# A change to a kernel

A Trainium2 kernel in Tile for eight cores. Each change is traced through the code before it is run; then its result is given, and at the end why.

## The inputs

From the reference program:

~~~python
kernel_name = 'mk_xattn_seq_d2_seqx_r4_44d6f7'
~~~

The reference program's inputs, by name, type and shape, before any split over the cores:

~~~text
x: bfloat16 [2, 512, 320]
ctx_768: bfloat16 [2, 1024, 192]
L0_xattn_Wq: bfloat16 [320, 320]
L0_xattn_Wk: bfloat16 [192, 320]
L0_xattn_Wv: bfloat16 [192, 320]
L0_xattn_Wq_ca: bfloat16 [4, 320]
L0_xattn_Wk_ca: bfloat16 [192, 320]
L0_xattn_Wv_ca: bfloat16 [192, 320]
L0_xattn_Wout: bfloat16 [320, 320]
L0_xattn_b_out: bfloat16 [320]
L1_xattn_n1_g: bfloat16 [320]
L1_xattn_n1_b: bfloat16 [320]
L1_xattn_q1: bfloat16 [320, 320]
L1_xattn_k1: bfloat16 [320, 320]
L1_xattn_v1: bfloat16 [320, 320]
L1_xattn_o1_w: bfloat16 [320, 320]
L1_xattn_o1_b: bfloat16 [320]
L1_xattn_n2_g: bfloat16 [320]
L1_xattn_n2_b: bfloat16 [320]
L1_xattn_q2: bfloat16 [320, 320]
L1_xattn_k2: bfloat16 [192, 320]
L1_xattn_v2: bfloat16 [192, 320]
L1_xattn_o2_w: bfloat16 [320, 320]
L1_xattn_o2_b: bfloat16 [320]
L1_xattn_n3_g: bfloat16 [320]
L1_xattn_n3_b: bfloat16 [320]
L1_xattn_ff_w1: bfloat16 [320, 2560]
L1_xattn_ff_b1: bfloat16 [2560]
L1_xattn_ff_w2: bfloat16 [1280, 320]
L1_xattn_ff_b2: bfloat16 [320]
~~~

## The kernel

This version passes the check below. Lines that stand in the diff are not repeated here, as marked.

~~~python
import numpy as np
import ml_dtypes
from concourse import bass, mybir
from concourse.kernels.custom_comms.operand import DstId, remote_transfer
from concourse.libnrt import (
    PhysicalAddress,
    get_dma_mask_from_physical,
    logical_to_physical_core_id,
)
BF = mybir.dt.bfloat16
F32 = mybir.dt.float32
ACT = mybir.ActivationFunctionType
ALU = mybir.AluOpType
POOL = mybir.EngineType.Pool
EPS = 1e-5
CW = 51
def input_shard_spec():
    return {}
def _phys(node4):
    return [logical_to_physical_core_id(lg, node4, trn_type="TRN2") for lg in range(128)]
def _bf(a):
    return np.ascontiguousarray(np.asarray(a, np.float32).astype(ml_dtypes.bfloat16))
def _ap(base, *dims):
    return bass.AP(base.tensor, base.offset, [base.ap[0], *[list(d) for d in dims]])
def kernel(tc, ins, outs):
    nc = tc.nc
    out = outs[0]
    V, A, PE, G, SP = nc.vector, nc.scalar, nc.tensor, nc.gpsimd, nc.sync
    I = {k: v for k, v in ins.items()}
    W0 = lambda n: I["L0_xattn_" + n]
    W1 = lambda n: I["L1_xattn_" + n]
    idx = np.linspace(0, 191, 512).astype(np.int64)
    gat = np.zeros((4, CW, 128), np.float32)
    for q in range(4):
        for r in range(128):
            gat[q, idx[128 * q + r] - 47 * q, r] = 1.0
    msk = np.zeros((128, 4), np.float32)
    for p in range(128):
        msk[p, (p // 16) % 4] = 1.0
    c_gat = nc.inline_tensor(_bf(gat.reshape(4 * CW, 128)), "c_gat")
    c_id = nc.inline_tensor(_bf(np.eye(128)), "c_id")
    msk2 = np.zeros((128, 6), np.float32)
    msk2[:, 0:4] = msk
    for p in range(80):
        msk2[p, 4 + p // 40] = 1.0
    c_msk = nc.inline_tensor(_bf(msk2), "c_msk")
    pid = SP.partition_id()
    batch = pid // 4
    quad = pid % 4
    from contextlib import ExitStack
    with ExitStack() as st:
        wp = st.enter_context(tc.sbuf_pool(name="wp", bufs=1))
        kp = st.enter_context(tc.sbuf_pool(name="kp", bufs=2))
        pp = st.enter_context(tc.sbuf_pool(name="pp", bufs=4))
        psS = st.enter_context(tc.psum_pool(name="psS", bufs=2))
        psO = st.enter_context(tc.psum_pool(name="psO", bufs=2))
        psM = st.enter_context(tc.psum_pool(name="psM", bufs=2))
        def wt(name, shape, dt=BF):
# ... lines 59 to 117 stand in the diff
        SP.dma_start(out=w1[64:65, 2, :], in_=W1("ff_b1")[:].unsqueeze(0))
# ... lines 119 to 134 stand in the diff
        G.memset(cva[:, :, 40:41], 1.0)
        vs = [wt("vs%d" % h, [64, 10, 33]) for h in range(2)]
        ks = [wt("ks%d" % h, [128, 64, 3]) for h in range(2)]
# ... lines 138 to 154 stand in the diff
        def peers(arm, dests, per):
            ph = _phys(arm.node_id_4 & 1)
            lg = arm.logical % 128
            base = lg - lg % 8
            me = ph[lg]
            taken, res = 0, []
            for d in dests:
                pd = ph[base + d]
                free = get_dma_mask_from_physical(me, pd) & ~taken
                es = [e for e in range(16) if free >> e & 1][:per]
                assert len(es) == per
                m = sum(1 << e for e in es)
                taken |= m
# ... lines 168 to 188 stand in the diff
                [(dst, m)] = peers(arm, [0], 8)
                cc.remote_dma_fused([
                    remote_transfer(dst_ids=[dst], dma_engine_mask=m, remote_sem=cc.sems[2 + h].sem,
                                    src=ypay[h][:], dst=ybuf[64 * h : 64 * h + 64, r, :])
                ])
                if r == 0:
                    cc.wait_inc(cc.sems[2 + h], 64, acquire=[ybuf[:]])
        def M(shape, dt=F32, name="M"):
            return psM.tile(shape, dt, name="M")
        def dup(base, n, step=160, cnt=64):
            return _ap(base, (step, 2), (1, cnt))
# ... lines 200 to 237 stand in the diff
            for c in range(4):
                PE.transpose(ps[:, c * 128 : (c + 1) * 128], xb[:, c, 80 * t : 80 * t + 80], ident[:])
            if t % 2 == 0:
                A.copy(out=xbT[:, t, :], in_=ps[:])
            else:
                V.tensor_copy(out=xbT[:, t, :], in_=ps[:])
        ps = M([80, 4, CW])
        for t in range(4):
# ... lines 246 to 251 stand in the diff
            S = psS.tile([128, 2, 512], F32, name="S")
            for c in range(2):
                for t in range(4):
                    mm(S[:, c, t * 2 * CW : (t + 1) * 2 * CW], xbT[:, t, (2 * g + c) * 128 : (2 * g + c + 1) * 128],
                       qc[:, t].rearrange("p i q -> p (i q)"), True, True)
            P = pp.tile([128, 2, 8 * CW], BF, name="Pc")
            A.activation(P[:], S[:, :, 0 : 8 * CW], ACT.Exp, scale=S40)
            for c in range(2):
                for hd in range(8):
# ... lines 261 to 316 stand in the diff
            if extra is not None:
                mm(ps[:], extra[0], extra[1], False, False)
            for c, n in KC:
                mm(ps[:], OT[0:n, c, :], w[0:n, c, :], False, c == 2)
            x = wt("%s%d" % (name, h), [64, 320], F32)
            V.tensor_tensor(out=x[:], in0=ps[:], in1=resid, op=ALU.add)
            return x
        def lnorm(x, s, h):
            bs = kp.tile([64, 6], F32, name="bs")
            V.bn_stats(out=bs[:], in_=x[:])
            ag = kp.tile([64, 2], F32, name="ag")
            V.bn_aggr(out=ag[:], in_=bs[:])
            ve = kp.tile([64, 1], F32, name="ve")
            V.tensor_scalar(out=ve[:], in0=ag[:, 1:2], scalar1=EPS, scalar2=None, op0=ALU.add)
            rs = kp.tile([64, 1], F32, name="rs")
            G.tensor_tensor(out=rs[:], in0=ve[:], in1=nhalf[:], op=ALU.pow)
            z = kp.tile([64, 320], BF, name="z")
            V.tensor_scalar(out=z[:], in0=x[:], scalar1=ag[:, 0:1], scalar2=rs[:], op0=ALU.subtract, op1=ALU.mult)
            ps = M([128, 3, 64], BF)
            for c, n in KC:
                PE.transpose(ps[0:n, c, :], z[:, c * 128 : c * 128 + n], ident[0:64, 0:64])
            for c, n in KC:
# ... lines 339 to 359 stand in the diff
            for u in range(2):
                for j in range(2):
                    mm(S[:, j, u * 256 : (u + 1) * 256], kfn(64 * j, u),
                       qb[64 * j : 64 * j + 64, u].rearrange("p s q -> p (s q)"), True, True)
            P = pp.tile([128, 2, 512], BF, name="P")
            A.activation(P[:], S[:], ACT.Exp, scale=0.25)
            for j in range(2):
                for u in range(2):
                    for s in range(2):
                        o = u * 256 + s * 128
                        p = 4 * u + 2 * j + s
                        mm(O[:, p, :], P[:, j, o : o + 128], vfn(p), first and j == 0 and u == 0 and s == 0, last,
# ... lines 372 to 399 stand in the diff
            for c, n in KC:
                PE.transpose(ps[0:n, c, 0:CW], hs[:, c * 128 : c * 128 + n], ident[0:CW, 0:CW])
            V.tensor_copy(out=t[:, 0:2, :], in_=ps[:, 0:2, 0:CW])
# ... lines 403 to 410 stand in the diff
                mm(ps[:, t, :], wq[0:n, c, 80 * t : 80 * t + 80], caT[0:n, c, :], c == 0, c == 2)
        q2c = bd("q2c", ps[:], CW)
        k2cT = wt("k2cT", [80, 4, 4])
        tok = [_ap(ctxT[:, k, 4 * 128 + 127 : 4 * 128 + 128], (128, 4)) for k in range(2)]
        ps = M([80, 4, 4])
        for t in range(4):
            for k in range(2):
                mm(ps[:, t, :], wkca[:, k, 80 * t : 80 * t + 80], tok[k], k == 0, k == 1)
        V.tensor_copy(out=k2cT[:], in_=ps[:])
        ps = M([4, 320])
        for k in range(2):
            mm(ps[:], tok[k], wvca[:, k, :], k == 0, k == 1)
        V.tensor_copy(out=cva[:, :, 0:40], in_=ps[:].rearrange("p (h d) -> p h d", h=8))
        S = psS.tile([128, 2, 512], F32, name="S")
        for t in range(4):
            mm(S[0:4, 0, t * 2 * CW : (t + 1) * 2 * CW], k2cT[:, t, :], q2c[:, t].rearrange("p i q -> p (i q)"), True, True)
        P2 = wt("P2", [4, 8 * CW])
        A.activation(P2[:], S[0:4, 0, 0 : 8 * CW], ACT.Exp, scale=S40)
        O2 = psM.tile([CW, 8, 41], F32, name="M")
        for hd in range(8):
            mm(O2[:, hd, :], P2[:, hd * CW : (hd + 1) * CW], cva[:, hd, :], hd == 0, True, skip_group_check=True)
        ca2T = caTr(norm_ca(O2, "cahs2"), "ca2T")
        ps = M([CW, 320])
        for c, n in KC:
# ... lines 435 to 451 stand in the diff
            V.tensor_copy(out=vs[h][:, :, 0:32], in_=ps[:].rearrange("p (t d) -> p t d", t=10))
            send_kv(h)
# ... lines 454 to 480 stand in the diff
            l1_tail(O1[qh], QB1[qh], [kself(kh, c) for c in range(2)], [vself(kh, c) for c in range(2)], last)
        selfpart(0, 0, True, False)
        selfpart(1, 0, True, False)
        selfpart(0, 1, False, True)
        def chainB(h):
            OT = o_norm(O1[h], 10, 16, h)
            x2 = o_proj(OT, o1, o1b, None, X1[h][:], "x2", h)
            hs = lnorm(x2, 1, h)
            return x2, qbd(qkT(q2, hs))
        X2, QB2 = [None, None], [None, None]
        X2[0], QB2[0] = chainB(0)
        selfpart(1, 1, False, True)
# ... lines 493 to 502 stand in the diff
                for c in range(4 * g, 4 * g + 4):
                    l1_main(O, QB2[h], kx(c), vx(c), c == 0, False)
                cs = range(4 * g, 4 * g + 4)
                l1_tail(O, QB2[h], [kx(c) for c in cs], [vx(c) for c in cs], g == 1)
            return O
        def chainC(h, O):
            OT = o_norm(O, 10, 16, h)
            x3 = o_proj(OT, o2, o2b, None, X2[h][:], "x3", h)
            hs = lnorm(x3, 2, h)
            return x3, hs
        def ffproj(hs, off):
            ps = psS.tile([128, 2, 512], F32, name="S")
            f = ps[:].rearrange("p a b -> p (a b)")
            for u in range(10):
                for c, n in ((0, 128), (1, 128), (2, 65)):
                    mm(f[:, u * 64 : (u + 1) * 64], w1[0:n, c, off + u * 128 : off + (u + 1) * 128], hs[0:n, c, :], c == 0, c == 2)
            return f
        Oc = cross(0)
        x3, hs3 = chainC(0, Oc)
        X3, H3 = [x3, None], [hs3, None]
        Oc = cross(1)
        X3[1], H3[1] = chainC(1, Oc)
        for h in range(2):
            fg = ffproj(H3[h], 1280)
            ge = kp.tile([128, 640], BF, name="ge")
            A.activation(ge[:], fg[:, 0:640], ACT.Gelu)
            fa = ffproj(H3[h], 0)
            pr = kp.tile([128, 640], BF, name="pr")
            V.tensor_tensor(out=pr[:], in0=fa[:, 0:640], in1=ge[:], op=ALU.mult)
            ps = M([64, 320])
            mm(ps[:], ones[0:1, :], fb2[:], True, False)
            for u in range(10):
                mm(ps[:], pr[:, u * 64 : (u + 1) * 64], w2[:, u, :], False, u == 9)
            V.tensor_tensor(out=ypay[h][:, 0:320], in0=ps[:], in1=X3[h][:], op=ALU.add)
            send_y(h)
            SP.dma_start(out=out[:].flatten_outer_dims().rearrange("(r a p) f -> a p r f", r=8, a=2)[h],
                         in_=ybuf[64 * h : 64 * h + 64, :, 0:320])
        cc.wait_inc(cc.sems[4], passed.remote_sem_inc(), acquire=[ybuf[:]])
~~~

## The check

Each version is built for the chip and then run in the instruction-level simulator with its race detector on. The run must end, and the outputs must be finite and agree with the reference within bounds. A version can fail by a data race, a semaphore race, a deadlock, NaN or inf, wrong values, a read of memory that it has not written, or a refusal by the build. The simulator fills memory that was never written with NaN and refuses most reads of bytes that still belong to an earlier tile. Tile gives a tile its slot at its first write; tiles of one tag take their slots in the order in which the code first writes them, while other ready work may be reordered; a deadlock over slots is found when the kernel is built.

## Change 1, to the kernel above

~~~diff
--- before.py
+++ after.py
@@ -59,59 +59,66 @@
             return wp.tile(shape, dt, name=name)
         xf = I["x"][:].flatten_outer_dims()
         cf = I["ctx_768"][:].flatten_outer_dims()
+        ident = wt("ident", [128, 128])
+        A.dma_start(out=ident[:], in_=c_id[:, :])
+        apid = A.partition_id()
+        aquad = apid % 4
+        xb = wt("xb", [128, 4, 320])
+        SP.dma_start(out=xb[:], in_=xf[bass.ds(batch * 512, 512), :].rearrange("(c p) d -> p c d", p=128))
         ctx = wt("ctx", [128, 8, 192])
         SP.dma_start(out=ctx[:], in_=cf[bass.ds(batch * 1024, 1024), :].rearrange("(p c) d -> p c d", p=128))
-        xo = wt("xo", [128, 320])
-        SP.dma_start(out=xo[:], in_=xf[bass.ds(pid * 128, 128), :])
-        xb = wt("xb", [128, 4, 320])
-        SP.dma_start(out=xb[:, :, 0:320], in_=xf[bass.ds(batch * 512, 512), :].rearrange("(c p) d -> p c d", p=128))
         cat = wt("cat", [4, CW])
         SP.dma_start(out=cat[:], in_=cf[bass.ds(batch * 1024 + 1020, 4), bass.ds(quad * 47, CW)])
-        gt = wt("gt", [CW, 128])
-        SP.dma_start(out=gt[:], in_=c_gat[bass.ds(quad * CW, CW), :])
-        xr = wt("xr", [64, 2, 320])
-        SP.dma_start(out=xr[:], in_=xf[bass.ds(pid * 128, 128), :].rearrange("(h p) d -> p h d", p=64))
-        ident = wt("ident", [128, 128])
-        A.dma_start(out=ident[:], in_=c_id[:, :])
+        wqca = wt("wqca", [4, 320])
+        A.dma_start(out=wqca[:], in_=W0("Wq_ca")[:])
         mask = wt("mask", [128, 6])
         A.dma_start(out=mask[:], in_=c_msk[:, :])
+        def slc(name, src, p, k):
+            t = wt(name, [p, k, 80])
+            A.dma_start(out=t[:], in_=src[:, bass.ds(aquad * 80, 80)].rearrange("(c p) n -> p c n", p=p))
+            return t
+        wks = slc("wks", W0("Wk"), 96, 2)
+        wqs = slc("wqs", W0("Wq"), 80, 4)
+        wvs = slc("wvs", W0("Wv"), 96, 2)
+        wkp = wt("wkp", [96, 2, 2, 64])
+        wqp = wt("wqp", [80, 4, 2, 64])
+        G.memset(wkp[:], 0.0)
+        G.memset(wqp[:], 0.0)
         def ld192(eng, name, src, pad=0):
             t = wt(name, [96, 2, 320 + pad])
             eng.dma_start(out=t[:, :, 0:320], in_=src[:].rearrange("(c p) n -> p c n", p=96))
-            if pad:
-                V.memset(t[:, :, 320:], 0.0)
             return t
-        def ld320(eng, name, src, n=320, pad=0, rows=128):
+        def ld320(eng, name, src, n=320, pad=0):
             t = wt(name, [128, 3, n + pad])
             eng.dma_start(out=t[:, 0:2, 0:n], in_=src[0:256, :].rearrange("(c p) n -> p c n", p=128))
             eng.dma_start(out=t[0:64, 2, 0:n], in_=src[256:320, :])
-            if pad:
-                V.memset(t[:, :, n:], 0.0)
             return t
         def ldrow(eng, name, src, n=320):
             t = wt(name, [1, n])
             eng.dma_start(out=t[:], in_=src[:].unsqueeze(0))
             return t
-        wk = ld192(A, "wk", W0("Wk"))
-        wq = ld320(A, "wq", W0("Wq"))
-        wqca = wt("wqca", [4, 320])
-        A.dma_start(out=wqca[:, 0:320], in_=W0("Wq_ca")[:])
-        wv = ld192(A, "wv", W0("Wv"))
+        wq = ld320(SP, "wq", W0("Wq"))
         wkca = ld192(SP, "wkca", W0("Wk_ca"))
         wvca = ld192(SP, "wvca", W0("Wv_ca"))
         wout = ld320(SP, "wout", W0("Wout"))
+        gt = wt("gt", [CW, 128])
+        SP.dma_start(out=gt[:], in_=c_gat[bass.ds(quad * CW, CW), :])
         b_out = ldrow(SP, "b_out", W0("b_out"))
+        xr = wt("xr", [64, 2, 320])
+        SP.dma_start(out=xr[:], in_=xf[bass.ds(pid * 128, 128), :].rearrange("(h p) d -> p h d", p=64))
+        ctxo = wt("ctxo", [128, 2, 192])
+        SP.dma_start(out=ctxo[:], in_=cf[bass.ds(batch * 1024 + quad * 256, 256), :].rearrange("(p c) d -> p c d", p=128))
+        k2 = ld192(SP, "k2", W1("k2"), 64)
+        v2 = ld192(SP, "v2", W1("v2"))
         lnv = wt("lnv", [6, 320])
         for i, n in enumerate(("n1_g", "n1_b", "n2_g", "n2_b", "n3_g", "n3_b")):
             SP.dma_start(out=lnv[i : i + 1, :], in_=W1(n)[:].unsqueeze(0))
-        q1 = ld320(SP, "q1", W1("q1"))
-        k1 = ld320(SP, "k1", W1("k1"))
+        k1 = ld320(SP, "k1", W1("k1"), pad=64)
         v1 = ld320(SP, "v1", W1("v1"))
-        k2 = ld192(SP, "k2", W1("k2"))
-        v2 = ld192(SP, "v2", W1("v2"))
+        q1 = ld320(SP, "q1", W1("q1"), pad=64)
         o1 = ld320(SP, "o1", W1("o1_w"))
         o1b = ldrow(SP, "o1b", W1("o1_b"))
-        q2 = ld320(SP, "q2", W1("q2"))
+        q2 = ld320(SP, "q2", W1("q2"), pad=64)
         o2 = ld320(SP, "o2", W1("o2_w"))
         o2b = ldrow(SP, "o2b", W1("o2_b"))
         w1 = ld320(SP, "w1", W1("ff_w1"), 2560)
@@ -119,16 +126,24 @@
         w2 = wt("w2", [128, 10, 320])
         SP.dma_start(out=w2[:], in_=W1("ff_w2")[:].rearrange("(c p) n -> p c n", p=128))
         fb2 = ldrow(SP, "fb2", W1("ff_b2"))
+        def dup_tail(w):
+            kn = w.shape[1]
+            if kn == 2:
+                G.tensor_copy(out=w[:, :, 320:384], in_=w[:, :, 256:320])
+            else:
+                G.tensor_copy(out=w[:, 0:2, 320:384], in_=w[:, 0:2, 256:320])
+                G.tensor_copy(out=w[0:64, 2, 320:384], in_=w[0:64, 2, 256:320])
         ones = wt("ones", [1, 64])
         G.memset(ones[:], 1.0)
-        lall = wt("lall", [128, 80], F32)
-        G.memset(lall[:], 1.0)
+        rall = wt("rall", [128, 64], F32)
+        G.memset(rall[:], 1.0)
         nhalf = wt("nhalf", [64, 1], F32)
         G.memset(nhalf[:], -0.5)
-        v0a = wt("v0a", [128, 8, 4, 81])
-        G.memset(v0a[:, :, :, 80:81], 1.0)
-        v2a = wt("v2a", [128, 8, 10, 33])
-        G.memset(v2a[:, :, :, 32:33], 1.0)
+        v0a = wt("v0a", [128, 8, 2, 41])
+        G.memset(v0a[:, :, :, 40:41], 1.0)
+        v2o = wt("v2o", [128, 2, 10, 33])
+        G.memset(v2o[:, :, :, 32:33], 1.0)
+        k2o = wt("k2o", [128, 3, 256])
         xa = wt("xa", [128, 4, 8, 41])
         G.memset(xa[:, :, :, 40:41], 1.0)
         cva = wt("cva", [4, 8, 41])
@@ -138,17 +153,23 @@
         hT = [[wt("hT%d_%d" % (s, h), [128, 3, 64]) for h in range(2)] for s in range(3)]
         for h in range(2):
             G.memset(vs[h][:, :, 32:33], 1.0)
-            G.memset(ks[h][64:128, :, 2:3], 0.0)
             G.memset(hT[2][h][64:65, 2, :], 1.0)
         ypay = [wt("ypay%d" % h, [64, 324]) for h in range(2)]
         for h in range(2):
             G.memset(ypay[h][:, 320:324], 0.0)
-        kall = wt("kall", [128, 2, 4, 192])
-        vall = wt("vall", [128, 2, 2, 330])
+        kall = [wt("kall%d" % h, [128, 4, 192]) for h in range(2)]
+        vall = [wt("vall%d" % h, [128, 2, 330]) for h in range(2)]
+        orv = [wt("orv%d" % h, [64, 4, 80]) for h in range(2)]
+        k2r = wt("k2r", [128, 4, 768])
+        v2r = wt("v2r", [128, 4, 660])
         ybuf = wt("ybuf", [128, 8, 324])
         G.memset(ybuf[:], 0.0)
         cc = st.enter_context(
-            tc.collective(replica_groups=[list(range(8))], shared_outs=[kall[:], vall[:], ybuf[:]], sems=5)
+            tc.collective(
+                replica_groups=[list(range(8))],
+                shared_outs=[t[:] for t in (*kall, *vall, *orv, k2r, v2r, ybuf)],
+                sems=8,
+            )
         )
         same = _phys(0) == _phys(1)
         narm = 128 if same else 512
@@ -168,21 +189,36 @@
                 res.append((DstId(rid=arm.pa.rid, pnc=PhysicalAddress.from_phys(pd).pnc), m))
             return res
         passed = cc.remote_sem_update_broadcast(cc.sems[4]).ins
-        def send_kv(h):
+        def flat(t):
+            return t.rearrange("p a b -> p (a b)") if len(t.shape) == 3 else t
+        def send_group(sem, per, build, acquire):
             for arm in tc.SwitchCoreId([POOL], n=narm):
                 r = arm.logical % 8
                 tr = []
-                for (dst, m) in peers(arm, range(r - r % 4, r - r % 4 + 4), 4):
+                lo = r - r % 4
+                for d, (dst, m) in enumerate(peers(arm, range(lo, lo + 4), 4)):
                     es = [e for e in range(16) if m >> e & 1]
-                    mk, mv = (1 << es[0]) | (1 << es[1]), (1 << es[2]) | (1 << es[3])
-                    tr.append(remote_transfer(dst_ids=[dst], dma_engine_mask=mk, remote_sem=cc.sems[h].sem,
-                                              src=ks[h][:].rearrange("p a b -> p (a b)"), dst=kall[:, h, r % 4, :]))
-                    hb = 64 * (r % 2)
-                    tr.append(remote_transfer(dst_ids=[dst], dma_engine_mask=mv, remote_sem=cc.sems[h].sem,
-                                              src=vs[h][:].rearrange("p a b -> p (a b)"),
-                                              dst=vall[hb : hb + 64, h, (r % 4) // 2, :]))
+                    pieces = build(r % 4, d)
+                    n = 4 // len(pieces)
+                    for i, (src, to) in enumerate(pieces):
+                        mk = sum(1 << e for e in es[n * i : n * i + n])
+                        tr.append(remote_transfer(dst_ids=[dst], dma_engine_mask=mk, remote_sem=cc.sems[sem].sem,
+                                                  src=src, dst=to))
                 cc.remote_dma_fused(tr)
-            cc.wait_inc(cc.sems[h], 16, acquire=[kall[:], vall[:]])
+            cc.wait_inc(cc.sems[sem], 16, acquire=acquire)
+        def send_kv(h):
+            def build(r, d):
+                hb = 64 * (r % 2)
+                return [(flat(ks[h][:]), kall[h][:, r, :]), (flat(vs[h][:]), vall[h][hb : hb + 64, r // 2, :])]
+            send_group(h, 2, build, [kall[h][:], vall[h][:]])
+        def send_o(h):
+            def build(r, d):
+                return [(on0[h][64 * (d % 2) : 64 * (d % 2) + 64, d // 2, :], orv[h][:, r, :])]
+            send_group(5 + h, 4, build, [orv[h][:]])
+        def send_k2():
+            def build(r, d):
+                return [(flat(k2o[:]), k2r[:, r, :]), (v2o[:].rearrange("p c t d -> p (c t d)"), v2r[:, r, :])]
+            send_group(7, 2, build, [k2r[:], v2r[:]])
         def send_y(h):
             for arm in tc.SwitchCoreId([POOL], n=narm):
                 r = arm.logical % 8
@@ -200,38 +236,22 @@
         def mm(o, l, r, start, stop, **kw):
             return PE.matmul(o, lhsT=l, rhs=r, start=start, stop=stop, **kw)
         nl = [0]
-        def norm_l(src, p):
-            n = src.shape[1]
-            V.tensor_copy(out=lall[0:p, nl[0] : nl[0] + n], in_=src)
+        def rcp(src, p):
+            n = int(np.prod(src.shape[1:]))
+            r = rall[0:p, nl[0] : nl[0] + n]
             nl[0] += n
-        ctxT = wt("ctxT", [96, 2, 1024])
-        for k in range(2):
-            for hf in range(2):
-                ps = M([96, 512], BF)
-                for c in range(4):
-                    PE.transpose(ps[:, c * 128 : (c + 1) * 128], ctx[:, hf * 4 + c, 96 * k : 96 * k + 96], ident[:])
-                if k == 0:
-                    V.tensor_copy(out=ctxT[:, k, hf * 512 : hf * 512 + 512], in_=ps[:])
-                else:
-                    A.copy(out=ctxT[:, k, hf * 512 : hf * 512 + 512], in_=ps[:])
-        xoT = wt("xoT", [128, 3, 128])
-        ps = M([128, 3, 128], BF)
-        for c in range(3):
-            n = 128 if c < 2 else 64
-            PE.transpose(ps[0:n, c, :], xo[:, c * 128 : c * 128 + n], ident[:])
-        V.tensor_copy(out=xoT[:, 0:2, :], in_=ps[:, 0:2, :])
-        V.tensor_copy(out=xoT[0:64, 2, :], in_=ps[0:64, 2, :])
+            if len(src.shape) == 3:
+                r = r.rearrange("p (a b) -> p a b", a=src.shape[1])
+            V.reciprocal(out=r, in_=src)
+            return r
         KC = ((0, 128), (1, 128), (2, 64))
         def bd(name, ps, n):
             t = wt(name, [80, 4, 2, n])
             for i in range(2):
                 V.tensor_scalar(out=t[:, :, i, :], in0=ps, scalar1=mask[0:80, 4 + i : 5 + i], scalar2=None, op0=ALU.mult)
             return t
-        ps = M([80, 4, 128])
-        for t in range(4):
-            for c, n in KC:
-                mm(ps[:, t, :], wq[0:n, c, 80 * t : 80 * t + 80], xoT[0:n, c, :], c == 0, c == 2)
-        q0 = [bd("q0_%d" % h, ps[:, :, 64 * h : 64 * h + 64], 64) for h in range(2)]
+        V.tensor_copy(out=wkp[:, :, :, 0:40], in_=wks[:].rearrange("p c (h d) -> p c h d", h=2))
+        V.tensor_copy(out=wqp[:, :, :, 0:40], in_=wqs[:].rearrange("p c (h d) -> p c h d", h=2))
         xbT = wt("xbT", [80, 4, 512])
         for t in range(4):
             ps = M([80, 512], BF)
@@ -246,6 +266,35 @@
             mm(ps[:, t, :], wqca[:, 80 * t : 80 * t + 80], cat[:], True, True)
         qc = bd("qc", ps[:], CW)
         G.tensor_copy(out=xa[:, :, :, 0:40], in_=xb[:].rearrange("p c (h d) -> p c h d", h=8))
+        ctxT = wt("ctxT", [96, 2, 1024])
+        def ctx_tr(hf):
+            for k in range(2):
+                ps = M([96, 512], BF)
+                for c in range(4):
+                    PE.transpose(ps[:, c * 128 : (c + 1) * 128], ctx[:, hf * 4 + c, 96 * k : 96 * k + 96], ident[:])
+                if k == 0:
+                    V.tensor_copy(out=ctxT[:, k, hf * 512 : hf * 512 + 512], in_=ps[:])
+                else:
+                    A.copy(out=ctxT[:, k, hf * 512 : hf * 512 + 512], in_=ps[:])
+        ctx_tr(0)
+        q0T = wt("q0T", [128, 512])
+        ps = M([128, 512])
+        for t in range(4):
+            mm(ps[:], wqp[:, t].rearrange("p h d -> p (h d)"), xbT[:, t, :], t == 0, t == 3)
+        V.tensor_copy(out=q0T[:], in_=ps[:])
+        k0T = wt("k0T", [128, 1024])
+        def k0proj(hf):
+            ps = M([128, 512])
+            for k in range(2):
+                mm(ps[:], wkp[:, k].rearrange("p h d -> p (h d)"), ctxT[:, k, hf * 512 : hf * 512 + 512], k == 0, k == 1)
+            V.tensor_copy(out=k0T[:, hf * 512 : hf * 512 + 512], in_=ps[:])
+        def v0proj(hf):
+            ps = M([128, 4, 80])
+            for c in range(4):
+                for k in range(2):
+                    mm(ps[:, c, :], ctxT[:, k, (hf * 4 + c) * 128 : (hf * 4 + c + 1) * 128], wvs[:, k, :], k == 0, k == 1)
+            V.tensor_copy(out=v0a[:, 4 * hf : 4 * hf + 4, :, 0:40], in_=ps[:].rearrange("p c (h d) -> p c h d", h=2))
+        k0proj(0)
         S40 = 40.0**-0.5
         Oca = psO.tile([CW, 8, 41], F32, name="O")
         for g in range(2):
@@ -261,56 +310,51 @@
                     mm(Oca[:, hd, :], P[:, c, hd * CW : (hd + 1) * CW], xa[:, 2 * g + c, hd, :],
                        g == 0 and c == 0 and hd == 0, g == 1 and c == 1, skip_group_check=True)
         def norm_ca(O, name):
-            rc = wt(name + "r", [CW, 8], F32)
-            V.reciprocal(out=rc[:], in_=O[:, :, 40])
+            rc = rcp(O[:, :, 40], CW)
             hs = wt(name, [CW, 320])
             V.tensor_tensor(out=hs[:].rearrange("p (h d) -> p h d", h=8), in0=O[:, :, 0:40],
-                            in1=rc[:].unsqueeze(2).to_broadcast([CW, 8, 40]), op=ALU.mult)
-            norm_l(O[:, :, 40], CW)
+                            in1=rc.unsqueeze(2).to_broadcast([CW, 8, 40]), op=ALU.mult)
             return hs
-        k0T = wt("k0T", [80, 4, 1024])
-        def k0proj(t):
-            for hf in range(2):
-                ps = M([80, 512])
-                for k in range(2):
-                    mm(ps[:], wk[:, k, 80 * t : 80 * t + 80], ctxT[:, k, hf * 512 : hf * 512 + 512], k == 0, k == 1)
-                V.tensor_copy(out=k0T[:, t, hf * 512 : hf * 512 + 512], in_=ps[:])
-        def vproj(c, w, dst, np_, d):
-            ps = M([128, 320])
-            for k in range(2):
-                mm(ps[:], ctxT[:, k, c * 128 : (c + 1) * 128], w[:, k, :], k == 0, k == 1)
-            V.tensor_copy(out=dst[:, c, :, 0 : 2 * d], in_=ps[:].rearrange("p (t d) -> p t d", t=np_))
         O0 = [None, None]
-        def l0_group(h, t, first, last):
+        on0 = [wt("on0_%d" % h, [128, 2, 80]) for h in range(2)]
+        q0v = q0T[:].rearrange("p (r h q) -> p r h q", r=4, h=2)
+        def l0_group(h, g):
             S = psS.tile([128, 2, 512], F32, name="S")
-            for c in range(8):
-                mm(S[:, c // 4, (c % 4) * 128 : (c % 4 + 1) * 128], k0T[:, t, c * 128 : (c + 1) * 128],
-                   q0[h][:, t].rearrange("p i q -> p (i q)"), True, True)
+            for c in range(2):
+                for hd in range(2):
+                    mm(S[:, hd, c * 256 : (c + 1) * 256], k0T[64 * hd : 64 * hd + 40, (2 * g + c) * 128 : (2 * g + c + 1) * 128],
+                       q0v[64 * hd : 64 * hd + 40, :, h, :], True, True)
             P = pp.tile([128, 2, 512], BF, name="P")
             A.activation(P[:], S[:], ACT.Exp, scale=S40)
             if O0[h] is None:
-                O0[h] = psO.tile([128, 4, 81], F32, name="O")
-            for c in range(8):
-                n = 128 if c < 4 else 127
-                mm(O0[h][:, t, :], P[0:n, c // 4, (c % 4) * 128 : (c % 4 + 1) * 128], v0a[0:n, c, t, :],
-                   first and c == 0, last and c == 7, skip_group_check=True)
+                O0[h] = psO.tile([128, 2, 2, 41], F32, name="O")
+            n = 128 if g < 2 else 127
+            for c in range(2):
+                for b in range(2):
+                    for hd in range(2):
+                        mm(O0[h][:, b, hd, :], P[0:n, hd, c * 256 + b * 128 : c * 256 + b * 128 + 128], v0a[0:n, 2 * g + c, hd, :],
+                           g == 0 and c == 0 and b == 0 and hd == 0, g == 3 and c == 1, skip_group_check=True)
+        def l0_done(h):
+            rc = rcp(O0[h][:, :, :, 40], 128)
+            V.tensor_tensor(out=on0[h][:].rearrange("p b (h d) -> p b h d", h=2), in0=O0[h][:, :, :, 0:40],
+                            in1=rc.unsqueeze(3).to_broadcast([128, 2, 2, 40]), op=ALU.mult)
+            send_o(h)
+        def tr64(src, dt=BF):
+            ps = M([128, 3, 64], BF)
+            for c, n in KC:
+                PE.transpose(ps[0:n, c, :], src[:, c * 128 : c * 128 + n], ident[0:64, 0:64])
+            OT = kp.tile([128, 3, 64], BF, name="OT")
+            V.tensor_copy(out=OT[:, 0:2, :], in_=ps[:, 0:2, :])
+            V.tensor_copy(out=OT[0:64, 2, :], in_=ps[0:64, 2, :])
+            return OT
         def o_norm(O, npair, d, h):
-            rc = kp.tile([128, npair], F32, name="rc")
-            V.reciprocal(out=rc[:], in_=O[:, :, 2 * d])
+            rc = rcp(O[:, :, 2 * d], 128)
             On = kp.tile([64, npair, 2, d], BF, name="On")
             for i in range(2):
                 sl = slice(64 * i, 64 * i + 64)
                 V.tensor_tensor(out=On[:, :, i, :], in0=O[sl, :, i * d : (i + 1) * d],
                                 in1=rc[sl].unsqueeze(2).to_broadcast([64, npair, d]), op=ALU.mult)
-            norm_l(O[:, :, 2 * d], 128)
-            ps = M([128, 3, 64], BF)
-            Of = On[:].rearrange("p t i d -> p (t i d)")
-            for c, n in KC:
-                PE.transpose(ps[0:n, c, :], Of[:, c * 128 : c * 128 + n], ident[0:64, 0:64])
-            OT = kp.tile([128, 3, 64], BF, name="OT")
-            V.tensor_copy(out=OT[:, 0:2, :], in_=ps[:, 0:2, :])
-            V.tensor_copy(out=OT[0:64, 2, :], in_=ps[0:64, 2, :])
-            return OT
+            return tr64(On[:].rearrange("p t i d -> p (t i d)"))
         def o_proj(OT, w, brow, extra, resid, name, h):
             ps = M([64, 320])
             mm(ps[:], ones[0:1, :], brow[:], True, False)
@@ -339,21 +383,17 @@
                 V.tensor_scalar(out=hT[s][h][0:n, c, :], in0=ps[0:n, c, :], scalar1=lnT[0:n, c, 2 * s : 2 * s + 1],
                                 scalar2=lnT[0:n, c, 2 * s + 1 : 2 * s + 2], op0=ALU.mult, op1=ALU.add)
             return hT[s][h]
-        def wcols(w, n, c, u):
-            return w[0:n, c, 128 * u : min(128 * u + 128, 320)]
         def qkT(w, hs):
             ps = M([128, 3, 64])
             for u in range(3):
-                m = 128 if u < 2 else 64
                 for c, n in KC:
-                    mm(ps[0:m, u, :], wcols(w, n, c, u), hs[0:n, c, :], c == 0, c == 2)
+                    mm(ps[:, u, :], w[0:n, c, 128 * u : 128 * u + 128], hs[0:n, c, :], c == 0, c == 2)
             return ps
         def qbd(ps):
             qb = kp.tile([128, 3, 4, 64], BF, name="qb")
             for u in range(3):
-                m = 128 if u < 2 else 64
-                V.tensor_tensor(out=qb[0:m, u], in0=ps[0:m, u, :].unsqueeze(1).to_broadcast([m, 4, 64]),
-                                in1=mask[0:m, 0:4].unsqueeze(2).to_broadcast([m, 4, 64]), op=ALU.mult)
+                V.tensor_tensor(out=qb[:, u], in0=ps[:, u, :].unsqueeze(1).to_broadcast([128, 4, 64]),
+                                in1=mask[:, 0:4].unsqueeze(2).to_broadcast([128, 4, 64]), op=ALU.mult)
             return qb
         def l1_main(O, qb, kfn, vfn, first, last):
             S = psS.tile([128, 2, 512], F32, name="S")
@@ -372,28 +412,23 @@
                            skip_group_check=True)
         def l1_tail(O, qb, kfns, vfns, last):
             n = len(kfns)
+            w = 256 * (n // 2)
             S = psS.tile([128, 2, 512], F32, name="S")
             for c in range(n):
-                mm(S[:, c // 2, (c % 2) * 256 : (c % 2) * 256 + 256], kfns[c](0, 2),
-                   qb[0:64, 2].rearrange("p s q -> p (s q)"), True, True)
+                b = 64 * (c % 2)
+                mm(S[:, c % 2, (c // 2) * 256 : (c // 2) * 256 + 256], kfns[c](b, 2),
+                   qb[b : b + 64, 2].rearrange("p s q -> p (s q)"), True, True)
             P = pp.tile([128, 2, 512], BF, name="P")
-            nb = (n + 1) // 2
-            A.activation(P[:, 0:nb], S[:, 0:nb], ACT.Exp, scale=0.25)
+            A.activation(P[:, :, 0:w], S[:, :, 0:w], ACT.Exp, scale=0.25)
             for c in range(n):
                 for s in range(2):
-                    mm(O[:, 8 + s, :], P[:, c // 2, (c % 2) * 256 + s * 128 : (c % 2) * 256 + s * 128 + 128],
-                       vfns[c](8 + s), False, last and c == n - 1, skip_group_check=True)
-        lnT = wt("lnT", [128, 3, 6], F32)
-        ps = M([128, 3, 6], BF)
-        for c, n in KC:
-            PE.transpose(ps[0:n, c, :], lnv[:, c * 128 : c * 128 + n], ident[0:6, 0:6])
-        V.tensor_copy(out=lnT[:, 0:2, :], in_=ps[:, 0:2, :])
-        V.tensor_copy(out=lnT[0:64, 2, :], in_=ps[0:64, 2, :])
-        k0proj(0)
-        l0_group_args = []
-        for c in range(8):
-            vproj(c, wv, v0a, 4, 40)
-        l0_group(0, 0, True, False)
+                    o = (c // 2) * 256 + s * 128
+                    mm(O[:, 8 + s, :], P[:, c % 2, o : o + 128], vfns[c](8 + s), False, last and c == n - 1,
+                       skip_group_check=True)
+        l0_group(0, 0)
+        v0proj(0)
+        ctx_tr(1)
+        k0proj(1)
         def caTr(hs, name):
             t = wt(name, [128, 3, CW])
             ps = M([128, 3, 64], BF)
@@ -403,8 +438,8 @@
             V.tensor_copy(out=t[0:64, 2, :], in_=ps[0:64, 2, 0:CW])
             return t
         caT = caTr(norm_ca(Oca, "cahs1"), "caT")
-        k0proj(1)
-        l0_group(0, 1, False, False)
+        l0_group(0, 1)
+        v0proj(1)
         ps = M([80, 4, CW])
         for t in range(4):
             for c, n in KC:
@@ -435,17 +470,41 @@
             mm(ps[:], ca2T[0:n, c, :], wout[0:n, c, :], c == 0, c == 2)
         caW = wt("caW", [CW, 320])
         V.tensor_copy(out=caW[:], in_=ps[:])
-        k0proj(2)
-        l0_group(0, 2, False, False)
-        k0proj(3)
-        l0_group(0, 3, False, True)
+        l0_group(0, 2)
+        l0_group(0, 3)
+        l0_done(0)
+        dup_tail(k2)
+        ctoT = wt("ctoT", [96, 2, 256])
+        ps = M([96, 2, 256], BF)
+        for k in range(2):
+            for c in range(2):
+                PE.transpose(ps[:, k, c * 128 : c * 128 + 128], ctxo[:, c, 96 * k : 96 * k + 96], ident[:])
+        V.tensor_copy(out=ctoT[:], in_=ps[:])
+        for us in ((0, 1), (2,)):
+            ps = M([128, 2, 256])
+            for i, u in enumerate(us):
+                for k in range(2):
+                    mm(ps[:, i, :], k2[:, k, 128 * u : 128 * u + 128], ctoT[:, k, :], k == 0, k == 1)
+            V.tensor_copy(out=k2o[:, us[0] : us[-1] + 1, :], in_=ps[:, 0 : len(us), :])
+        for c in range(2):
+            ps = M([128, 320])
+            for k in range(2):
+                mm(ps[:], ctoT[:, k, c * 128 : (c + 1) * 128], v2[:, k, :], k == 0, k == 1)
+            V.tensor_copy(out=v2o[:, c, :, 0:32], in_=ps[:].rearrange("p (t d) -> p t d", t=10))
+        lnT = wt("lnT", [128, 3, 6], F32)
+        ps = M([128, 3, 6], BF)
+        for c, n in KC:
+            PE.transpose(ps[0:n, c, :], lnv[:, c * 128 : c * 128 + n], ident[0:6, 0:6])
+        V.tensor_copy(out=lnT[:, 0:2, :], in_=ps[:, 0:2, :])
+        V.tensor_copy(out=lnT[0:64, 2, :], in_=ps[0:64, 2, :])
+        for w in (k1, q1, q2):
+            dup_tail(w)
         def chainA(h):
-            OT = o_norm(O0[h], 4, 40, h)
+            OT = tr64(flat(orv[h][:]))
             x1 = o_proj(OT, wout, b_out, (gt[:, 64 * h : 64 * h + 64], caW[:]), xr[:, h, :], "x1", h)
             hs = lnorm(x1, 0, h)
             pk = qkT(k1, hs)
-            V.tensor_copy(out=ks[h][:, :, 0:2].rearrange("p q u -> p u q"), in_=pk[:, 0:2, :])
-            V.tensor_copy(out=ks[h][0:64, :, 2], in_=pk[0:64, 2, :])
+            V.tensor_copy(out=ks[h][:].rearrange("p q u -> p u q"), in_=pk[:])
             ps = M([64, 320])
             for c, n in KC:
                 mm(ps[:], hs[0:n, c, :], v1[0:n, c, :], c == 0, c == 2)
@@ -454,27 +513,19 @@
             qb = qbd(qkT(q1, hs))
             return x1, qb
         X1, QB1 = [None, None], [None, None]
+        for g in range(4):
+            l0_group(1, g)
+        l0_done(1)
         X1[0], QB1[0] = chainA(0)
-        for t in range(4):
-            l0_group(1, t, t == 0, t == 3)
         X1[1], QB1[1] = chainA(1)
-        k2T = wt("k2T", [128, 3, 1024])
-        for u in range(3):
-            m = 128 if u < 2 else 64
-            for hf in range(2):
-                ps = M([128, 512])
-                for k in range(2):
-                    mm(ps[0:m, :], wcols(k2, 96, k, u), ctxT[:, k, hf * 512 : hf * 512 + 512], k == 0, k == 1)
-                V.tensor_copy(out=k2T[0:m, u, hf * 512 : hf * 512 + 512], in_=ps[0:m, :])
-        for c in range(8):
-            vproj(c, v2, v2a, 10, 16)
+        send_k2()
         O1 = [psO.tile([128, 10, 33], F32, name="O") for _ in range(2)]
         def kself(kh, c):
             def f(base, u):
-                return _ap(kall[base : base + 64, kh, 2 * c, u : u + 1], (3, 128))
+                return _ap(kall[kh][base : base + 64, 2 * c, u : u + 1], (3, 128))
             return f
         def vself(kh, c):
-            return lambda p: vall[:, kh, c, p * 33 : (p + 1) * 33]
+            return lambda p: vall[kh][:, c, p * 33 : (p + 1) * 33]
         def selfpart(qh, kh, first, last):
             for c in range(2):
                 l1_main(O1[qh], QB1[qh], kself(kh, c), vself(kh, c), first and c == 0, False)
@@ -493,10 +544,10 @@
         X2[1], QB2[1] = chainB(1)
         def kx(c):
             def f(base, u):
-                return k2T[base : base + 64, u, c * 128 : (c + 1) * 128]
+                return k2r[base : base + 64, c // 2, u * 256 + (c % 2) * 128 : u * 256 + (c % 2) * 128 + 128]
             return f
         def vx(c):
-            return lambda p: v2a[:, c, p, :]
+            return lambda p: v2r[:, c // 2, (c % 2) * 330 + p * 33 : (c % 2) * 330 + (p + 1) * 33]
         def cross(h):
             O = psO.tile([128, 10, 33], F32, name="O")
             for g in range(2):
~~~

### Trace

1. The diff, hunk by hunk.
- Loads: `ident`, `xb`, `ctx` move up; `xo` goes; `wks`, `wqs`, `wvs` (80-column head slices) and zero-padded `wkp`, `wqp` arrive; `ctxo` is new; `k2`, `k1`, `q1`, `q2` gain 64 columns.
- Constants: `dup_tail` fills columns 320:384; `lall` becomes `rall` [128,64]; `v0a` shrinks to [128,8,2,41]; `v2a` becomes `v2o`; `k2o` is new.
- Collective: `kall`, `vall` split per half; `orv`, `k2r`, `v2r` added; `sems` goes from 5 to 8.
- Sends: `send_group` with `send_kv`, `send_o` (sems 5, 6), `send_k2` (sem 7).
- Compute: `rcp` replaces `norm_l`; `ctx_tr`, `q0T`, `k0proj(hf)`, `v0proj(hf)`; `l0_group(h, g)` over token chunks; `l0_done`, `tr64`.
- `qkT`, `qbd`, `l1_tail` use full 128 partitions for u=2.
- The body order is rewritten; `kx`, `vx`, `kself`, `vself` read the exchanged buffers.

2. Are the slices and their loads consistent? `wqs` takes Wq rows 80c+p, matching `xbT[:, t]`, and `wks` takes rows 96c+p, matching `ctxT[:, k]`. `aquad` comes from `A.partition_id()` and is used on the A queue; `quad` stays on SP. `G.memset(wkp[:], 0.0)` precedes the V copies of columns 0:40, so columns 40:63 of each head are zero. Closed.

3. Does `rall` overflow? `rcp` takes 8 columns for `Oca`, 8 for `O2`, 4 for each `O0` (8), 10 for each of two chainB and two chainC calls (40). The sum is 64, the exact width. The three-dimensional case has n=4 and is viewed as [128,2,2], matching `rc.unsqueeze(3).to_broadcast([128, 2, 2, 40])`. Closed. `norm_l` only fed `lall`, which no remaining line reads.

4. Do the semaphore counts hold? In `send_kv` a sender uses two pieces of two engines per destination, and four senders give 16, the old constant. `send_y` with 8 engines and 8 senders waits for 64, confirming one per engine. `send_o` has one piece with `n = 4 // 1` engines: 4 × 4 = 16. `send_k2`: 2 × 2 × 4 = 16. Semaphores 0,1 / 2,3 / 4 / 5,6 / 7 are distinct and fit `sems=8`. Each wait follows the core's own send, in the same order on all cores, so no cycle forms. Closed.

5. Does `send_o` pick the right rows? `q0T` columns are tokens r·128 + h·64 + q. For fixed h the right operand is 256 columns (r, q); block b covers ranks 2b and 2b+1, so rank d lies at partitions 64·(d%2) in block d//2. The source `on0[h][64 * (d % 2) : ..., d // 2, :]` matches. The receiver stores sender r's two heads in `orv[h][:, r, :]`, giving 320 columns in head order for `tr64`. Closed.

6. Are the PSUM banks of the layer-0 scores safe? `S[:, hd, ...]` is written from row base 64·hd, so bank hd sees one row tile only. The Trainium skill's PSUM page says different row tiles must not write one bank at the same time; here they write different banks. The new `l1_tail` puts base 64·(c%2) into bank c%2, also one row tile per bank. For n=2, w=256 and c//2=0; for n=4, w=512. Closed.

7. Do rows 64:128 of u=2 exist? `k1`, `q1`, `q2`, `k2` get columns 320:384 from `dup_tail` before chainA and before the `k2o` projection. `qkT` then yields 128 rows, and `ks[h][:]` is written whole. Closed.

8. Who writes `v0a`? The writers are `G.memset(v0a[:, :, :, 40:41], 1.0)`, which covers column 40 only, and in `v0proj(hf)`:
`V.tensor_copy(out=v0a[:, 4 * hf : 4 * hf + 4, :, 0:40], ...)`.
The reader is in `l0_group`: `v0a[0:n, 2 * g + c, hd, :]`, all 41 columns, issued inside the same call right after the `Exp`. The question is whether each chunk is written before it is read.

9. The calls in code order: `ctx_tr(0)`, the q0 projection, `k0proj(0)`, the `Oca` loops, the definitions, then
`l0_group(0, 0)`
`v0proj(0)`
`ctx_tr(1)`
`k0proj(1)`.
First trip, g=0: c=0 and c=1 read chunks 0 and 1. `v0proj(0)`, the only writer of columns 0:40 of chunks 0 to 3, comes after. No earlier `v0proj` call stands in the diff; after its definition only `k0proj(0)` is called. Removed code had `vproj(c, wv, v0a, 4, 40)` for all eight chunks before `l0_group(0, 0, True, False)`.

10. Could scheduling save it? Dependencies are tracked by the order in which accesses are traced, so the later copy is a write after read: it is made to wait for the matmuls, not the reverse. `v0a` comes from `wp` under its own name with `bufs=1`, so no previous contents give it values. The first PV matmul, g=0, c=0, b=0, hd=0, therefore reads 40 never-written columns on 128 partitions. This holds on every core and schedule.

11. The other trips: `l0_group(0, 1)` reads chunks 2, 3 after `v0proj(0)`; `l0_group(0, 2)` and `(0, 3)` read chunks 4 to 7 after `v0proj(1)`; the four `l0_group(1, g)` come later still. Only `l0_group(0, 0)` is early. Its S operands, `k0T` columns 0:256 and `q0T`, are written by then, so the read of `v0a` is what breaks.

12. Remaining places. psO first writes run `Oca`, `O0[0]`, `O0[1]`, `O1[0]`, `O1[1]`, then the `O` of `cross(0)` and of `cross(1)`; `Oca` is read by `norm_ca` before `O0[1]`, `O0[0]` by `l0_done(0)` before `O1[0]`, and `O1[0]` and `O1[1]` by `chainB` before `cross(0)`, so no slot cycle appears. `kx` indexes u·256 + (c%2)·128 in 768 columns, and `vx` (c%2)·330 + p·33 in 660; both match the flattened `k2o` and `v2o`.

13. Forecast: the run meets a certain fault early, the PV matmul of `l0_group(0, 0)` reading `v0a[..., 0:40]` of chunks 0 and 1 before `v0proj(0)` has written them. Because the memory holds the NaN fill, the same fault would spread as NaN through `O0[0]`, `on0[0]` and `orv[0]` if not named at the read. The primary form is the read of never-written memory, with NaN the nearest alternative label. No other fault was found.

Verdict before the run: it reads memory that it has not written, or goes out of bounds (chance of passing: 3 in 100).

### Result

The version read memory that it had not written, or went out of bounds.

~~~text
concourse.bass_interp.WorkerFailure: Worker process crashed during simulation: 1 (exit code 1), 2 (exit code 1), 3 (exit code 1), 4 (exit code 1), 5 (exit code 1), 6 (exit code 1), 7 (exit code 1), 8 (exit code 1)
Worker 1 raised RuntimeError: Attempt to read data for sbuf tensor v0a_203 (id: 42) accessed memory that's partially uninitialized
(The other workers' errors are in this exception's `raised`, and on stderr.)
~~~

## Trying a fix

Steps 8 to 11 found this fault: the message's tensor `v0a_203` is `v0a`, and all 8 workers fail because each runs `l0_group(0, 0)` first. A repair must write chunks 0 and 1 earlier; `v0proj(0)` can go first, since `ctx_tr(0)` already supplies its `ctxT` columns.

~~~diff
--- before.py
+++ after.py
@@ -426,6 +426,6 @@
                     mm(O[:, 8 + s, :], P[:, c % 2, o : o + 128], vfns[c](8 + s), False, last and c == n - 1,
                        skip_group_check=True)
+        v0proj(0)
         l0_group(0, 0)
-        v0proj(0)
         ctx_tr(1)
         k0proj(1)
~~~

`v0proj(0)` writes columns 0:40 of chunks 0 to 3 before the first group reads chunks 0 and 1, and the memset supplies column 40. Its `psM` tile is drained by its own copy, so the swap adds no slot cycle and no space. The remaining risk is a second fault hidden so far in the new exchanges, above all `send_o` and `send_k2`; their counts of 16 and their layouts agree with their readers. Chance of passing: 84 in 100.

The patched version passed the check.

The pass confirms that the read of unwritten `v0a` is gone and that no second fault showed; the patched version was not run on a chip. It cures the fault and gives up only the issue of the first group's scores ahead of the V projection. Splitting `l0_group(0, 0)` at its PV matmuls would keep that. The log prints the reason for worker 1 alone; for the other seven it is inferred from the shared code.

## Why change 1 failed

Tile orders accesses to the same bytes as the code issues them: a writer issued after a reader waits for that reader and cannot supply it. The removed code was safe because `vproj(c, wv, v0a, 4, 40)` filled all eight chunks before `l0_group(0, 0, True, False)`.

A chip would be harmed (not run): by the code, the matmuls would multiply whatever bytes SBUF held, so `O0[0]` would be wrong.

The trace in hindsight. Steps 8 to 10 decided it and hold: the writers of `v0a`, the call order, and the write-after-read direction of the dependency.

Step 4 is false where it says "Each wait follows the core's own send, in the same order on all cores". By default `cc.wait_inc` executes nothing; this core's later accesses to the `acquire=` buffers wait. Its counts of 16 stand, and its conclusion of no cycle is borne out by the patched version. Step 1 is wrong on one load: `ctx` does not move up, since it was the first load before and now follows `ident` and `xb`; nothing in the verdict rests on it. Step 2 names the zero columns of each padded head as 40:63; with a width of 64 and copies into 0:40 they are 40:64, and its conclusion stands.

The pass of the patched version, which differs only in the moved call, also settles for the check, build and simulator together, the doubts on `rall` width, semaphore counts and psO slots. Nothing shown says that the simulator checks row tiles that share a PSUM bank, so the score banks rest on step 6's reading of the code.

To carry over. When a reordered kernel splits one projection into per-half calls, list for each consumer call the chunks it reads and check that the call writing those chunks is issued earlier; a memset of a single ones column does not cover the rest of the row.
